# A change to a kernel

A Trainium2 kernel in raw Bass. Each change is traced through the code before it is run; then its result is given, and at the end why.

## The inputs

From the reference program:

~~~python
kernel_name = 'mk_adaln_d1_jaxref_r8_2aa181'
~~~

The reference program's inputs, by name, type and shape:

~~~text
L0_attn_x: float32 [8, 256, 512]
L0_attn_codes_attn: int32 [4, 512, 512]
L0_attn_scales_attn: float32 [4, 512, 8]
L0_attn_codes_gu: int32 [2, 1792, 512]
L0_attn_scales_gu: float32 [2, 1792, 8]
L0_attn_codes_down: int32 [512, 1792]
L0_attn_scales_down: float32 [512, 28]
L0_attn_lora_A_h: float32 [6, 16, 512]
L0_attn_lora_A_down: float32 [16, 1792]
L0_attn_lora_B_attn: float32 [4, 512, 16]
L0_attn_lora_B_gu: float32 [2, 1792, 16]
L0_attn_lora_B_down: float32 [512, 16]
L0_ffn_W_gate: float16 [1792, 512]
L0_ffn_W_up: float16 [1792, 512]
L0_ffn_W_down: float16 [512, 1792]
L0_c: float32 [8, 512]
L0_wmod: float32 [512, 3072]
~~~

## The kernel

This version passes the check below. Parts that the changes do not touch are left out, as marked.

~~~python
import concourse.bass as bass
from concourse import mybir
from contextlib import ExitStack
P = 128
NB, SEQ, H, I, R = 8, 256, 512, 1792, 16
T = NB * SEQ
KT = H // P
MT = I // P
TG, GT = 4, 512
TT = T // P
BLOCK = 64
UNIT = 12 * P
HALF = MT // 2
EPS = 1e-5
SHIFT = [-0.035814154893159866, -3.722414255142212, -0.4697154462337494, -3.2984719276428223,
         -1.0957497358322144, -2.6926143169403076, -1.9447404146194458]
OFFSET = [0.011445658281445503, 0.013174708932638168, 0.15736202895641327, 0.17014329135417938,
          0.338535875082016, 0.3751530349254608, 0.3761288821697235]
LEAD = 0.0039697647687094795
NF = len(SHIFT)
WS = 256.0
MS = 64.0
HS = 1.0 / 16.0
def adaln_kernel(nc, x, codes_attn, scales_attn, codes_gu, scales_gu, codes_down, scales_down,
                 lora_A_h, lora_A_down, lora_B_attn, lora_B_gu, lora_B_down,
                 W_gate, W_up, W_down, cond, wmod, gates_dram, out):
    f32, f16, i32 = mybir.dt.float32, mybir.dt.float16, mybir.dt.int32
# ... lines 28 to 32 left out
    with ctx:
        def sb(name, nbytes):
            return ctx.enter_context(nc.sbuf_tensor(name, [P, nbytes // 4], f32))
        def view(region, at, dt, n):
            size = 2 if dt == f16 else 4
            v = region[:, at // 4:(at + n * size) // 4]
            return v if dt == f32 else v.bitcast(dt)
        def sem(name):
            return ctx.enter_context(nc.semaphore(name))
        HID = sb("hidden_region", HALF * 2 * T * 2)
        X1 = sb("x1_region", TT * 2 * KT * P * 2)
        Z = sb("z_region", TT * H * 4)
        WD = sb("down_weights_region", MT * 2 * H * 2)
        DQ = sb("dequant_region", 5 * UNIT * 4)
        NAT = sb("natural_region", 2 * UNIT * 2)
# ... lines 48 to 63 stand in the diff
        z = view(Z, 0, f32, TT * H).rearrange("p (t n) -> p t n", t=TT)
        hid = view(HID, 0, f16, HALF * 2 * T).rearrange("p (m a n) -> p m a n", m=HALF, a=2)
        hid2 = view(HID, 0, f16, MT * 2 * GT).rearrange("p (m a n) -> p m a n", m=MT, a=2)
        WdT = view(WD, 0, f16, MT * 2 * H).rearrange("p (m a n) -> p m a n", m=MT, a=2)
# ... lines 68 to 70 left out
        acc = view(DQ, 3 * UNIT * 4, f32, 2 * UNIT).rearrange("p (s n) -> p s n", s=2)
        nat = view(NAT, 0, f16, 2 * UNIT).rearrange("p (a n) -> p a n", a=2)
        srow = view(SR, 0, f32, 2 * GT).rearrange("p (s n) -> p s n", s=2)
        A_gu = view(LSH, 0, f16, 2 * H)
        B_dn = view(LSH, 2 * H * 2, f16, H)
        codesZ = view(Z, 0, i32, 2 * UNIT).rearrange("p (s n) -> p s n", s=2)
        codesW = view(WD, 0, i32, 2 * UNIT).rearrange("p (s n) -> p s n", s=2)
        xin = view(Z, 2 * UNIT * 4, f32, 4 * 2 * H).rearrange("p (s j n) -> p s j n", s=4, j=2)
        hmod1 = view(Z, 2 * UNIT * 4 + 4 * 4096, f32, 2 * H).rearrange("p (k n) -> p k n", k=KT)
        WoT = view(HID, 32768, f16, 2 * 4 * H).rearrange("p (a o n) -> p a o n", a=2, o=4)
        M1T = view(HID, 40960, f16, 4 * 2 * H).rearrange("p (k a n) -> p k a n", k=4, a=2)
        qkvS = view(HID, 49152, f16, 2 * 2 * H).rearrange("p (s a n) -> p s a n", s=2, a=2)
        raw_sa = view(HID, 53248, f32, 128).rearrange("p (m t s) -> p m t s", m=4, t=4)
        raw_sg = view(HID, 53760, f32, 224).rearrange("p (g m s) -> p g m s", g=2, m=MT)
        raw_sd = view(HID, 54656, f32, 112).rearrange("p (t m s) -> p t m s", t=4, m=MT)
        sc_o = view(HID, 55104, f32, 32)
        sc_q = view(HID, 55232, f32, 96).rearrange("p (t m s) -> p t m s", t=4, m=3)
        rawA = view(HID, 0, f32, 6 * H + I)
        rawB = view(HID, 19456, f32, 48 * R).rearrange("p (t r) -> p t r", t=48)
        Bst = view(HID, 22528, f16, 48 * 96).rearrange("p (t c) -> p t c", t=48)
        A_at = view(WTR, 0, f16, 4 * H)
        B_at = view(WTR, 4096, f16, 4 * H)
        wm = view(X1, 0, f32, 2 * 4 * H).rearrange("p (s k n) -> p s k n", s=2, k=4)
        rows = view(X1, 16384, f32, 6 * H).rearrange("p (j n) -> p j n", j=6)
# ... lines 95 to 101 stand in the diff
        hmod2 = view(SR, 4096, f32, 2 * H).rearrange("p (k n) -> p k n", k=KT)
        ffn_nat = view(NAT, 0, f16, 2 * UNIT).rearrange("p (s n) -> p s n", s=2)
        F_gu = view(DQ, 0, f16, MT * 2 * H).rearrange("p (m g n) -> p m g n", m=MT, g=2)
        F_d = view(WD, 0, f16, MT * H).rearrange("p (m n) -> p m n", m=MT)
        orow = view(WTR, 0, f32, 2 * H).rearrange("p (s n) -> p s n", s=2)
        gateB = view(WTR, 4096, f32, 2 * H).rearrange("p (s n) -> p s n", s=2)
        bank = [ctx.enter_context(nc.psum_tensor(f"bank{i}", [P, 512], f32)) for i in range(8)]
        gate_bank, up_bank, prep_bank, out_bank = bank[0:2], bank[2:4], bank[4:6], bank[4:6]
        d_bank, ln_bank, fold_bank = bank[0:2], bank[6:8], bank[0:4]
        ffn_gu_bank = bank[2][:, :].bitcast(f16)
        ffn_d_bank = bank[3][:, 0:256].bitcast(f16)
        stack_clear, ident_ready, lora_b_in, lora_a_in, scales_in, cond_in = map(
# ... lines 114 to 129 stand in the diff
        g_done, u_done, silu_done, hid_mul, hid_hi, hid_lo = map(
            sem, ["g_done", "u_done", "silu_done", "hid_mul", "hid_hi", "hid_lo"])
        d_done, z_evac, y_step, x2_done, xg_in = map(
            sem, ["d_done", "z_evac", "y_step", "x2_done", "xg_in"])
        ffn_in = [sem("ffn_in0"), sem("ffn_in1")]
        ffn_T, ffn_gu_out, ffn_d_out = map(sem, ["ffn_T", "ffn_gu_out", "ffn_d_out"])
        gateb_in, o_done, o_mul, out_ready = map(sem, ["gateb_in", "o_done", "o_mul", "out_ready"])
        out_dma = [sem("out_dma0"), sem("out_dma1")]
        def wait(eng, s, value):
            if isinstance(value, int) and value <= 0:
# ... lines 140 to 145 stand in the diff
            def load_x(b):
                if b >= 4:
                    sp.wait_ge(ln_T, b - 3)
# ... lines 149 to 156 stand in the diff
                    src = codes_attn[3, 0:3 * P].rearrange("(t p) n -> p t n", p=P)
                elif q == 1:
                    src = codes_attn[3, 3 * P:4 * P].rearrange("(t p) n -> p t n", p=P)
                else:
                    src = codes_attn[0:3, (q - 2) * P:(q - 1) * P].rearrange("m p n -> p m n")
                n = 1 if q == 1 else 3
                sp.dma_start(codesZ[:, q % 2, 0:n * H].rearrange("p (t n) -> p t n", t=n), src)\
                    .then_inc(codes_in[q % 2], 16)
            def load_mlp(m, p, codes, first):
# ... lines 166 to 169 left out
                sp.dma_start(codes[:, p, 0:2 * H].rearrange("p (g n) -> p g n", g=2),
                             codes_gu[:, bass.ds(m * P, P)].rearrange("g p n -> p g n"))\
                    .then_inc(codes_in[p], 16)
                sp.dma_start(codes[:, p, 2 * H:3 * H].rearrange("p (t n) -> p t n", t=4),
                             codes_down[:, bass.ds(m * P, P)].rearrange("(t p) n -> p t n", p=P))\
                    .then_inc(codes_in[p], 16)
            def load_wmod(n, j):
                if n >= 2:
                    sp.wait_ge(mod_done, n - 1)
                sp.dma_start(wm[:, n % 2], wmod[:, j * H:(j + 1) * H].rearrange("(k p) n -> p k n", p=P))\
# ... lines 180 to 195 stand in the diff
                         scales_down.rearrange("(t p) s -> p t s", p=P)).then_inc(scales_mlp_in, 16)
            load_x(2)
            load_x(3)
            load_attn(4)
            sp.wait_ge(clamp_step, 8)
            sp.dma_start(gates_dram[0], rows[0:NB, 2]).then_inc(gates_out, 16)
            sp.dma_start(gates_dram[1], rows[0:NB, 5]).then_inc(gates_out, 16)
# ... lines 203 to 233 left out
            def store(tg):
                for j in range(4):
                    sp.wait_ge(out_ready, 4 * tg + j + 1)
                    sp.dma_start(out_rows[bass.ds(tg * GT + j * P, P)], orow[:, j % 2]).then_inc(out_dma[j % 2], 16)
            sp.wait_ge(x2_done, TT)
# ... lines 239 to 241 left out
                load_gate(tg + 1)
            store(3)
            sp.wait_ge(out_dma[0], 16 * TT // 2)
            sp.wait_ge(out_dma[1], 16 * TT // 2)
# ... lines 246 to 251 stand in the diff
                               pattern=[[-1, P]], channel_multiplier=1).then_inc(ident_ready, 1)
            def low_a(dst, src):
                pool.tensor_tensor(dst, src, dst, ALU.subtract).then_inc(a_ready, 1)
            def ln_power(c, n):
                pool.wait_ge(ln_var, c + 1)
                pool.tensor_tensor(rstd[:, 0:n], varpe[:, 0:n], minus_half[:, 0:n], ALU.pow).then_inc(ln_rstd, 1)
            def ln_low(L, b, dst, hmod):
                pool.wait_ge(ln_hi, L + 1)
                view4 = dst[:, bass.ds(2 * b, 2)].rearrange("p j a k n -> p a k j n")
                pool.tensor_tensor(view4[:, 1], hmod.rearrange("p k (j n) -> p k j n", j=2), view4[:, 0],
                                   ALU.subtract).then_inc(ln_lo, 1)
            def natural_low(q, p, n):
                pool.wait_ge(nat_hi, q + 1)
                t = n // 3 if n == UNIT else 0
                for c in range(3):
# ... lines 267 to 272 stand in the diff
            def mlp_tile(m, p, slot, finish):
                for tg in range(TG):
                    hidden_low(4 * m + tg, tg % 2, hid[:, slot, :, tg * GT:(tg + 1) * GT])
# ... lines 276 to 302 stand in the diff
            ln_low(6, 6, hT, hmod1)
            ln_low(7, 7, hT, hmod1)
            natural_low(Q0, 0, UNIT)
            with pool.Fori(0, 3) as i:
                mlp_tile(2 * i, 0, 2 * i, True)
                mlp_tile(2 * i + 1, 1, 2 * i + 1, True)
            mlp_tile(6, 0, 6, True)
# ... lines 310 to 320 left out
            with pool.Fori(0, TG) as tg:
                with pool.Fori(0, MT // 2) as i:
                    for s in range(2):
# ... lines 324 to 352 stand in the diff
                     else [0, 3, 4, 5, 6, 7][q])
                act.activation(nat[:, 0, 0:n], acc[:, p, 0:n], ACT.Copy).then_inc(nat_hi, 1)
            def stack(g, bk, n, dst):
                act.wait_ge(lora_T, g + 1)
                act.activation(dst, bk[0:96, 0:n * 64].bitcast(f16).rearrange("p (t n) -> p t n", t=n),
                               ACT.Copy).then_inc(lora_out, 1)
            def prep_high(j, bk, dst, src=None):
                act.wait_ge(prep_done, j + 1)
                act.activation(dst, bk[:, :] if src is None else src(bk), ACT.Copy).then_inc(prep_hi, 1)
# ... lines 362 to 373 left out
            def silu(n, s):
                act.wait_ge(g_done, n + 1)
                wait(act, hid_lo, n - 1)
                return act.activation(srow[:, s], gate_bank[s][:, :], ACT.Silu,
                                      scale=1.0 / WS)
            def hidden_high(n, s, dst):
                act.wait_ge(hid_mul, n + 1)
                act.activation(dst[:, 0], srow[:, s], ACT.Copy).then_inc(hid_hi, 1)
            act.wait_ge(codes_in[0], 16)
            for i in range(NF):
                square(0, 0, i, codesZ, UNIT)
                if i == 1:
# ... lines 386 to 423 stand in the diff
                    stack(3, bank[7], 6, loraM[0:96, 8:14, 0:128])
                if ot == 2:
                    stack(4, bank[6], 8, loraM[0:96, 0:8, 128:256])
                    stack(5, bank[7], 6, loraM[0:96, 8:14, 128:256])
                if ot == 3:
                    stack(6, bank[6], 4, B_dn[0:96].rearrange("p (t n) -> p t n", t=4))
# ... lines 430 to 437 stand in the diff
            def x1_high(tg, k):
                act.wait_ge(x1_done, 4 * tg + k + 1)
                act.activation(x1T[:, 4 * tg:4 * tg + 4, 0, k], bank[k % 2][:, :].rearrange("p (t n) -> p t n", t=4),
# ... lines 441 to 448 stand in the diff
            square(Q0, 0, 2, codesZ, UNIT)
            x1_high(0, 3)
            ln_modulate(4, 4, 0, hT, hmod1)
            x1_high(1, 0)
            square(Q0, 0, 3, codesZ, UNIT)
            x1_high(1, 1)
            ln_modulate(5, 5, 0, hT, hmod1)
            x1_high(1, 2)
# ... lines 457 to 462 stand in the diff
            ln_modulate(7, 7, 0, hT, hmod1)
            x1_high(2, 2)
            square(Q0, 0, 6, codesZ, UNIT)
# ... lines 466 to 473 stand in the diff
            prep_high(J0, prep_bank[0], WT[:, 0, 0, 0])
            square(Q1, 1, 2, codesZ, UNIT)
            x1_high(3, 3)
# ... lines 477 to 508 left out
            mlp_tile(0, 0, 0, True, True, codesZ)
            mlp_tile(1, 1, 1, True, True, codesZ)
            with act.Fori(1, 3) as i:
# ... lines 512 to 519 stand in the diff
                    act.activation(z[:, 2 * b + j], d_bank[j][:, :], ACT.Copy, scale=1.0 / (WS * HS))\
                        .then_inc(z_evac, 1)
            mlp_tile(7, 1, 0, True, True, codesW)
# ... lines 523 to 558 left out
        def _(dve):
            dve.memset(Bst[:, :, :], 0.0).then_inc(stack_clear, 1)
            K = LEAD * WS
            dve.wait_ge(scales_in, 16)
            dve.tensor_scalar(sc_o.rearrange("p (t s) -> p t s", t=4), raw_sa[:, 3], K, None, ALU.mult)
            dve.tensor_scalar(sc_q.rearrange("p t m s -> p m t s"), raw_sa[:, 0:3], K, None, ALU.mult)\
                .then_inc(scales_ready, 1)
            def linear(q, p, codes, scale, n):
                wait(dve, nat_lo, 3 * (q - 1))
                dve.scalar_tensor_tensor(acc[:, p, 0:n].rearrange("p (s c) -> p s c", c=BLOCK),
# ... lines 569 to 577 stand in the diff
                                         ALU.add, ALU.mult).then_inc(sq_used, 1)
            def prep_low(j, bk, dst, hi, src=None):
                dve.wait_ge(prep_hi, j + 1)
                dve.tensor_tensor(dst, bk[:, :] if src is None else src(bk), hi, ALU.subtract).then_inc(prep_evac, 1)
            def ln_statistics(c, tiles):
                n = len(tiles)
                for t in range(n):
                    last = dve.bn_stats(stats[:, t], tiles[t])
                last.then_inc(ln_stat, 1)
                dve.wait_ge(ln_stat, 2 * c + 1)
                for t in range(n):
                    last = dve.bn_aggr(moments[:, t], stats[:, t])
# ... lines 590 to 592 left out
            def ln_normalise(c, L, tiles, dst):
                dve.wait_ge(ln_rstd, c + 1)
                for t in range(len(tiles)):
                    last = dve.tensor_scalar(dst[t], tiles[t], moments[:, t, 0:1], rstd[:, t:t + 1],
                                             ALU.subtract, ALU.mult)
                    if t % 2:
                        last.then_inc(ln_xn, 1)
                dve.wait_ge(ln_xn, L + len(tiles) // 2)
            def x_tiles(c):
                return [xin[:, (2 * c + t // 2) % 4, t % 2] for t in range(4)]
            def ln_first(c):
                for b in (2 * c, 2 * c + 1):
                    dve.wait_ge(x_in[b % 4], 16 * (b // 4 + 1))
# ... lines 606 to 616 stand in the diff
                dve.scalar_tensor_tensor(clamp[0:NB, 1], g, -1.0, g, ALU.mult, ALU.max).then_inc(clamp_step, 1)
                dve.wait_ge(clamp_step, 4 * c + 2)
                dve.tensor_scalar(clamp[0:NB, 1], clamp[0:NB, 1], 0.25, None, ALU.max).then_inc(clamp_step, 1)
                dve.wait_ge(clamp_step, 4 * c + 3)
                dve.scalar_tensor_tensor(g, clamp[0:NB, 0], -1.0, clamp[0:NB, 1], ALU.add, ALU.mult)\
                    .then_inc(clamp_step, 1)
# ... lines 623 to 629 stand in the diff
            dve.tensor_copy(csT.rearrange("p k b -> p (k b)"), bank[7][:, 0:4 * NB]).then_inc(cs_ready, 1)
            product(0, 0, 1, UNIT)
            dve.wait_ge(lora_a_in, 16 * 7)
            dve.tensor_copy(A_at[0:96], rawA[0:96, 0:4 * H]).then_inc(a_hi, 1)
            dve.tensor_copy(A_gu[0:96], rawA[0:96, 4 * H:6 * H]).then_inc(a_hi, 1)
            dve.tensor_copy(loraM[0:96, :, 256:384], rawA[0:96, 6 * H:].rearrange("p (m n) -> p m n", m=MT))\
                .then_inc(a_hi, 1)
# ... lines 637 to 720 stand in the diff
            for k in range(KT):
# ... lines 722 to 729 stand in the diff
            prep_low(J0, prep_bank[0], WT[:, 0, 0, 1], WT[:, 0, 0, 0])
            product(Q1, 1, 1, UNIT)
            x1_low(3, 3)
# ... lines 733 to 818 left out
                    output(tg, j)
            group(0)
            with dve.Fori(1, TG) as tg:
# ... lines 822 to 828 stand in the diff
            last.then_inc(cs_T, 1)
            def lora_transpose(g, bk, t0, n):
# ... lines 831 to 840 stand in the diff
            def three_passes(dst, lhs, rhs, first, end):
                pe.matmul(dst, lhs[0], rhs[0], start=first, stop=False)
                pe.matmul(dst, lhs[0], rhs[1], start=False, stop=False)
                return pe.matmul(dst, lhs[1], rhs[0], start=False, stop=end)
            def prep(j, bk, blocks):
                wait(pe, prep_evac, j - 1)
                for c, (cols, rowf, colf) in enumerate(blocks):
                    dst = bk[:, c * P:(c + 1) * P]
                    pe.matmul(dst, nat[:, 0, cols], ident, start=True, stop=False)
                    pe.matmul(dst, nat[:, 1, cols], ident, start=False, stop=False)
                    last = pe.matmul(dst, rowf, colf, start=False, stop=True)
                last.then_inc(prep_done, 1)
            def prep_wo(q, t, ot):
                prep(ot, prep_bank[ot % 2],
                     [(slice(t * H + o * P, t * H + (o + 1) * P), A_at[0:96, 3 * H + o * P:3 * H + (o + 1) * P],
                       B_at[0:96, 3 * H + ot * P:3 * H + (ot + 1) * P]) for o in range(4)])
            def prep_qkv(ot):
                bk = prep_bank[ot % 2]
                pe.wait_ge(nat_lo, 3 * (3 + ot))
                pe.wait_ge(prep_evac, 3 + ot)
                for m in range(3):
                    pe.matmul(bk[:, :], ident, nat[:, 0, m * H:(m + 1) * H], start=(m == 0), stop=False)
                    pe.matmul(bk[:, :], ident, nat[:, 1, m * H:(m + 1) * H], start=False, stop=False)
                    last = pe.matmul(bk[:, :], B_at[0:96, m * H + ot * P:m * H + (ot + 1) * P],
                                     A_at[0:96, m * H:(m + 1) * H], start=False, stop=(m == 2))
                last.then_inc(prep_done, 1)
            def fold(ot):
# ... lines 868 to 877 stand in the diff
                for k in range(KT):
                    for j in range(2):
                        at = (k % 2) * SEQ + j * P
                        last = pe.transpose(ln_bank[k // 2][:, at:at + P], src[:, j, k * P:(k + 1) * P], identF)
                last.then_inc(ln_T, 1)
            pe.wait_ge(bst_ready, 1)
            pe.wait_ge(bst_hi, 2)
# ... lines 885 to 914 stand in the diff
                    lora_transpose(3, bank[7], 24, 6)
                elif ot == 2:
                    pe.wait_ge(lora_out, 4)
                    lora_transpose(4, bank[6], 30, 8)
                    lora_transpose(5, bank[7], 38, 6)
                else:
                    pe.wait_ge(lora_out, 6)
# ... lines 922 to 929 stand in the diff
            ln_transpose(3, xin[:, 3])
            def prep_mlp(m, p, t):
                j = J0 + 3 * m + t
                pe.wait_ge(nat_lo, 3 * (Q0 + m) + t + 1)
                lm = loraM[:, m]
                if t < 2:
                    blocks = [(slice(t * H + k * P, t * H + (k + 1) * P),
                               A_gu[0:96, t * H + k * P:t * H + (k + 1) * P], lm[0:96, t * P:(t + 1) * P])
                              for k in range(KT)]
                else:
                    blocks = [(slice(2 * H + o * P, 2 * H + (o + 1) * P), lm[0:96, 256:384],
# ... lines 941 to 1090 left out
~~~

## The check

Each version is built for the chip and then run in the instruction-level simulator with its race detector on. The run must end, and the outputs must be finite and agree with the reference within bounds. A version can fail by a data race, a semaphore race, a deadlock, NaN or inf, wrong values, a read of memory that it has not written, or a refusal by the build. The simulator fills memory that was never written with NaN and refuses most reads of bytes that still belong to an earlier tile.

## Change 1, to the kernel above

~~~diff
--- before.py
+++ after.py
@@ -48,16 +48,17 @@
         WTR = sb("weights_region", 2 * 2 * 2 * H * 2)
         SR = sb("scratch_region", 8192)
         LSH = sb("lora_shared_region", (2 * H + H) * 2)
-        CST = sb("constants_region", 512 + 256 + 256 + 512 + 1344 + 192)
+        CST = sb("constants_region", 512 + 3 * 256 + 512 + 1344 + 224)
         identF = view(CST, 0, f32, P)
         ident = view(CST, 512, f16, P)
         identS = view(CST, 768, f16, P)
-        modT = view(CST, 1024, f32, NB * 16).rearrange("p (b c) -> p b c", b=NB)
-        sc_gu = view(CST, 1536, f32, MT * 24).rearrange("p (m s) -> p m s", m=MT)
-        small = view(CST, 2880, f32, 48)
+        identK = view(CST, 1024, f16, P)
+        modT = view(CST, 1280, f32, NB * 16).rearrange("p (b c) -> p b c", b=NB)
+        sc_gu = view(CST, 1792, f32, MT * 24).rearrange("p (m s) -> p m s", m=MT)
+        small = view(CST, 3136, f32, 56)
         stats = small[:, 0:24].rearrange("p (t s) -> p t s", t=4)
         moments = small[:, 24:32].rearrange("p (t s) -> p t s", t=4)
-        varpe, rstd, minus_half = small[:, 32:36], small[:, 36:40], small[:, 40:44]
+        varpe, rstd, minus_half, offset0 = small[:, 32:36], small[:, 36:40], small[:, 40:44], small[:, 44:45]
         def acts(region):
             return view(region, 0, f16, TT * 2 * KT * P).rearrange("p (t a k n) -> p t a k n", t=TT, a=2, k=KT)
         hT, x1T, h2T = acts(HID), acts(X1), acts(X1)
@@ -95,7 +96,6 @@
         clamp = view(X1, 28672, f32, 2 * H).rearrange("p (s n) -> p s n", s=2)
         crow = view(SR, 4096, f32, H)
         csT = view(SR, 6144, f32, 4 * NB).rearrange("p (k b) -> p k b", k=4)
-        mrow = srow
         xr = view(WTR, 0, f32, 2 * H).rearrange("p (j n) -> p j n", j=2)
         gateA = view(WTR, 4096, f32, H)
         xn2 = view(SR, 0, f32, 2 * H).rearrange("p (j n) -> p j n", j=2)
@@ -114,16 +114,16 @@
             sem, ["stack_clear", "ident_ready", "lora_b_in", "lora_a_in", "scales_in", "cond_in"])
         bst_hi, bst_ready, lora_T, lora_out, a_hi, a_ready, scales_ready, scales_mlp_in = map(
             sem, ["bst_hi", "bst_ready", "lora_T", "lora_out", "a_hi", "a_ready", "scales_ready", "scales_mlp_in"])
-        silu_c, cs_T, cs_ready, mod_done, row_done, modT_T, modT_ready, clamp_step, gates_out = map(
-            sem, ["silu_c", "cs_T", "cs_ready", "mod_done", "row_done", "modT_T", "modT_ready",
+        silu_c, cs_T, cs_ready, mod_done, row_done, modT_ready, clamp_step, gates_out = map(
+            sem, ["silu_c", "cs_T", "cs_ready", "mod_done", "row_done", "modT_ready",
                   "clamp_step", "gates_out"])
         wmod_in = [sem("wmod_in0"), sem("wmod_in1")]
         codes_in = [sem("codes_in0"), sem("codes_in1")]
         x_in = [sem(f"x_in{s}") for s in range(4)]
-        sq_ready, lin_done, sq_used, chain, nat_hi, nat_lo = map(
-            sem, ["sq_ready", "lin_done", "sq_used", "chain", "nat_hi", "nat_lo"])
+        sq_ready, lead_sq, lead_sum, lead_done, lin_done, sq_used, nat_hi, nat_lo = map(
+            sem, ["sq_ready", "lead_sq", "lead_sum", "lead_done", "lin_done", "sq_used", "nat_hi", "nat_lo"])
         prep_done, prep_hi, prep_evac = map(sem, ["prep_done", "prep_hi", "prep_evac"])
-        fold_done, m_step, m_hi, m_lo = map(sem, ["fold_done", "m_step", "m_hi", "m_lo"])
+        fold_done, m_hi, m_lo = map(sem, ["fold_done", "m_hi", "m_lo"])
         ln_stat, ln_var, ln_rstd, ln_xn, ln_T, ln_mod, ln_hi, ln_lo = map(
             sem, ["ln_stat", "ln_var", "ln_rstd", "ln_xn", "ln_T", "ln_mod", "ln_hi", "ln_lo"])
         x1_done, x1_hi, x1_lo = map(sem, ["x1_done", "x1_hi", "x1_lo"])
@@ -140,6 +140,12 @@
                 return
             eng.wait_ge(s, value)
         Q0, J0 = 6, 8
+        LEADS = 7
+        def squares(q):
+            if isinstance(q, int) and q <= LEADS:
+                return NF * q - max(q - 1, 0)
+            return NF * q - LEADS
+        CODES_IN = [16, 16, 32, 32, 48, 48, 80, 80]
         block = ctx.enter_context(nc.Block())
         @block.sync
         def _(sp):
@@ -149,8 +155,10 @@
                 sp.dma_start(xin[:, b % 4], x_rows[b * SEQ:(b + 1) * SEQ].rearrange("(j p) n -> p j n", p=P))\
                     .then_inc(x_in[b % 4], 16)
             def slot_free(q):
-                wait(sp, sq_ready, 7 * (q - 1))
-                wait(sp, lin_done, q - 1)
+                if isinstance(q, int) and q < 2:
+                    return
+                sp.wait_ge(sq_ready, squares(q - 1))
+                sp.wait_ge(sq_used, NF * (q - 2) + 1)
             def load_attn(q):
                 slot_free(q)
                 if q == 0:
@@ -180,16 +188,27 @@
                     .then_inc(wmod_in[n % 2], 16)
             sp.dma_start(raw_sa, scales_attn.rearrange("m (t p) s -> p m t s", p=P)).then_inc(scales_in, 16)
             load_attn(0)
+            sp.dma_start(crow[0:NB], cond).then_inc(cond_in, 16)
+            sp.dma_start(rawB[:, 0:16].rearrange("p (m t) r -> p m t r", m=4),
+                         lora_B_attn.rearrange("m (t p) r -> p m t r", p=P)).then_inc(lora_b_in, 16)
+            sp.dma_start(rawB[:, 16:44].rearrange("p (g t) r -> p g t r", g=2),
+                         lora_B_gu.rearrange("g (t p) r -> p g t r", p=P)).then_inc(lora_b_in, 16)
+            sp.dma_start(rawB[:, 44:48], lora_B_down.rearrange("(t p) r -> p t r", p=P)).then_inc(lora_b_in, 16)
+            load_attn(1)
             load_wmod(0, 0)
+            for m in range(6):
+                sp.dma_start(rawA[0:96, m * H:(m + 1) * H], lora_A_h[m].unsqueeze(0).broadcast_to([6, R, H]))\
+                    .then_inc(lora_a_in, 16)
+            sp.dma_start(rawA[0:96, 6 * H:6 * H + I], lora_A_down.unsqueeze(0).broadcast_to([6, R, I]))\
+                .then_inc(lora_a_in, 16)
+            load_wmod(1, 1)
             load_x(0)
             load_x(1)
-            load_attn(1)
-            load_wmod(1, 1)
+            load_attn(2)
             load_wmod(2, 3)
-            load_attn(2)
             load_wmod(3, 4)
+            load_attn(3)
             load_wmod(4, 2)
-            load_attn(3)
             load_wmod(5, 5)
             sp.dma_start(raw_sg, scales_gu.rearrange("g (m p) s -> p g m s", p=P)).then_inc(scales_mlp_in, 16)
             sp.dma_start(raw_sd.rearrange("p t m s -> p t (m s)"),
@@ -246,6 +265,7 @@
         @block.gpsimd
         def _(pool):
             pool.memset(minus_half, -0.5)
+            pool.memset(offset0, OFFSET[0])
             pool.memset(identF, 0.0).then_inc(ident_ready, 1)
             pool.wait_ge(ident_ready, 1)
             pool.affine_select(out=identF, in_=identF, compare_op=ALU.not_equal, fill=1.0, base=0,
@@ -267,6 +287,14 @@
                     part = slice(c * t, (c + 1) * t) if t else slice(c * P, n if c == 2 else (c + 1) * P)
                     pool.tensor_tensor(nat[:, 1, part], acc[:, p, part], nat[:, 0, part], ALU.subtract)\
                         .then_inc(nat_lo, 1)
+            def lead(q, p, scale, n):
+                pool.wait_ge(lead_sq, q)
+                pool.tensor_tensor(acc[:, p, 0:n], acc[:, p, 0:n], offset0.broadcast_to([P, n]), ALU.add)\
+                    .then_inc(lead_sum, 1)
+                pool.wait_ge(lead_sum, q)
+                blocks = acc[:, p, 0:n].rearrange("p (s c) -> p s c", c=BLOCK)
+                pool.tensor_tensor(blocks, blocks, scale.unsqueeze(2).broadcast_to([P, n // BLOCK, BLOCK]),
+                                   ALU.mult).then_inc(lead_done, 1)
             def hidden_low(n, s, dst):
                 pool.wait_ge(hid_hi, n + 1)
                 pool.tensor_tensor(dst[:, 1], srow[:, s], dst[:, 0], ALU.subtract).then_inc(hid_lo, 1)
@@ -276,27 +304,34 @@
                     if finish and tg == 0:
                         natural_low(Q0 + m + 1, 1 - p, UNIT)
             grp = slice(32, 48)
-            ln_power(0, 4)
-            pool.wait_ge(ln_rstd, 1)
+            pool.wait_ge(scales_ready, 1)
+            lead(1, 1, sc_o[:, 24:32], H)
             pool.wait_ge(a_hi, 3)
+            pool.wait_ge(lead_done, 1)
             low_a(A_at[grp], rawA[grp, 0:4 * H])
-            pool.wait_ge(a_ready, 1)
-            natural_low(0, 0, UNIT)
-            pool.wait_ge(nat_lo, 3)
             low_a(A_gu[grp], rawA[grp, 4 * H:6 * H])
             low_a(loraM[grp, :, 256:384], rawA[grp, 6 * H:].rearrange("p (m n) -> p m n", m=MT))
             pool.wait_ge(a_ready, 3)
+            ln_power(0, 4)
+            natural_low(0, 0, UNIT)
+            lead(2, 0, sc_q[:, 0].rearrange("p m s -> p (m s)"), UNIT)
             natural_low(1, 1, H)
+            lead(3, 1, sc_q[:, 1].rearrange("p m s -> p (m s)"), UNIT)
             ln_low(0, 0, hT, hmod1)
             natural_low(2, 0, UNIT)
+            lead(4, 0, sc_q[:, 2].rearrange("p m s -> p (m s)"), UNIT)
             ln_low(1, 1, hT, hmod1)
-            for ot in range(1, 4):
-                natural_low(2 + ot, ot % 2, UNIT)
-                if ot == 3:
-                    ln_power(1, 4)
+            natural_low(3, 1, UNIT)
+            lead(5, 1, sc_q[:, 3].rearrange("p m s -> p (m s)"), UNIT)
+            natural_low(4, 0, UNIT)
+            pool.wait_ge(scales_ready, 2)
+            lead(6, 0, sc_gu[:, 0], UNIT)
+            natural_low(5, 1, UNIT)
+            ln_power(1, 4)
             ln_low(2, 2, hT, hmod1)
             ln_low(3, 3, hT, hmod1)
             ln_power(2, 4)
+            lead(7, 1, sc_gu[:, 1], UNIT)
             ln_low(4, 4, hT, hmod1)
             ln_power(3, 4)
             ln_low(5, 5, hT, hmod1)
@@ -324,29 +359,26 @@
                         hidden_low(4 * MT + tg * MT + 2 * i + s, s, hid2[:, 2 * i + s])
         @block.scalar
         def _(act):
-            act.dma_start(crow[0:NB], cond).then_inc(cond_in, 16)
-            act.dma_start(rawB[:, 0:16].rearrange("p (m t) r -> p m t r", m=4),
-                          lora_B_attn.rearrange("m (t p) r -> p m t r", p=P)).then_inc(lora_b_in, 16)
-            for m in range(6):
-                act.dma_start(rawA[0:96, m * H:(m + 1) * H], lora_A_h[m].unsqueeze(0).broadcast_to([6, R, H]))\
-                    .then_inc(lora_a_in, 16)
-            act.dma_start(rawB[:, 16:44].rearrange("p (g t) r -> p g t r", g=2),
-                          lora_B_gu.rearrange("g (t p) r -> p g t r", p=P)).then_inc(lora_b_in, 16)
-            act.dma_start(rawB[:, 44:48], lora_B_down.rearrange("(t p) r -> p t r", p=P)).then_inc(lora_b_in, 16)
-            act.dma_start(rawA[0:96, 6 * H:6 * H + I], lora_A_down.unsqueeze(0).broadcast_to([6, R, I]))\
-                .then_inc(lora_a_in, 16)
             act.wait_ge(ident_ready, 2)
             act.activation(ident, identF, ACT.Copy).then_inc(ident_ready, 1)
             act.activation(identS, identF, ACT.Copy, scale=WS * HS).then_inc(ident_ready, 1)
+            act.activation(identK, identF, ACT.Copy, scale=3.0 * WS / HS).then_inc(ident_ready, 1)
             act.wait_ge(cond_in, 16)
             act.activation(crow[0:NB], crow[0:NB], ACT.Silu).then_inc(silu_c, 1)
             def square(q, p, i, codes, n):
-                if i == 0:
+                if isinstance(q, int) and 0 < q <= LEADS and i <= 3:
+                    act.wait_ge(sq_used, NF * q + i - 3)
+                elif i == 0:
                     wait(act, sq_used, NF * q)
                 elif i >= 3:
                     act.wait_ge(sq_used, NF * q + i - 2)
                 act.activation(sq[:, i % 3, 0:n], codes[:, p, 0:n], ACT.Square, bias=SHIFT[i], scale=0.25)\
                     .then_inc(sq_ready, 1)
+            def lead_square(q, p, n):
+                act.wait_ge(codes_in[p], CODES_IN[q])
+                wait(act, nat_lo, 3 * (q - 1))
+                act.activation(acc[:, p, 0:n], codesZ[:, p, 0:n], ACT.Square, bias=SHIFT[0], scale=0.25)\
+                    .then_inc(lead_sq, 1)
             def natural_high(q, p, n):
                 act.wait_ge(sq_used, NF * (q + 1))
                 wait(act, prep_done, (J0 + 3 * (q - Q0)) if not isinstance(q, int) or q >= Q0
@@ -386,38 +418,39 @@
                     act.wait_ge(lora_b_in, 48)
                     act.wait_ge(stack_clear, 1)
                     act.activation(Bst[:, :, 0:R], rawB[:, :, :], ACT.Copy, scale=WS).then_inc(bst_hi, 1)
+                if i == 4:
+                    lead_square(1, 1, H)
                 if i == 2:
                     act.activation(Bst[:, :, 32:32 + R], rawB[:, :, :], ACT.Copy, scale=WS).then_inc(bst_hi, 1)
             stack(0, bank[0], 8, B_at[0:96, 0:1024].rearrange("p (t n) -> p t n", t=8))
             stack(1, bank[1], 8, B_at[0:96, 1024:2048].rearrange("p (t n) -> p t n", t=8))
-            act.wait_ge(codes_in[1], 16)
-            square(1, 1, 0, codesZ, H)
-            natural_high(0, 0, UNIT)
             for i in range(1, NF):
                 square(1, 1, i, codesZ, H)
-            act.wait_ge(codes_in[0], 16 * 2)
-            square(2, 0, 0, codesZ, UNIT)
-            for t in range(3):
-                prep_high(t, prep_bank[t % 2], WoT[:, 0, :, t * P:(t + 1) * P],
-                          lambda bk: bk[:, :].rearrange("p (o n) -> p o n", o=4))
-            natural_high(1, 1, H)
+                if i == 2:
+                    natural_high(0, 0, UNIT)
+            lead_square(2, 0, UNIT)
             for ot in range(4):
                 p = ot % 2
-                if ot > 0:
-                    act.wait_ge(codes_in[p], 16 * (ot // 2 + 2))
-                for i in range(1 if ot == 0 else 0, NF):
+                for i in range(1, NF):
                     square(2 + ot, p, i, codesZ, UNIT)
-                    if ot > 0 and i == 0:
+                    if ot == 0 and i < 4:
+                        prep_high(i - 1, prep_bank[(i - 1) % 2], WoT[:, 0, :, (i - 1) * P:i * P],
+                                  lambda bk: bk[:, :].rearrange("p (o n) -> p o n", o=4))
+                    if ot == 0 and i == 3:
+                        natural_high(1, 1, H)
+                    if ot > 0 and i == 1:
                         natural_high(1 + ot, 1 - p, UNIT)
-                    if ot == 1 and i == 1:
+                    if ot == 1 and i == 2:
                         ln_modulate(1, 1, 0, hT, hmod1)
-                    if i == 3 and ot == 0:
+                    if i == 4:
+                        lead_square(3 + ot, 1 - p, UNIT)
+                    if i == 5 and ot == 0:
                         prep_high(3, prep_bank[1], WoT[:, 0, :, 3 * P:4 * P],
                                   lambda bk: bk[:, :].rearrange("p (o n) -> p o n", o=4))
-                    elif i == 3:
+                    elif i == 4:
                         prep_high(3 + ot, prep_bank[1 - p], qkvS[:, 1 - p, 0])
                 if ot == 0:
-                    act.wait_ge(modT_ready, 1)
+                    act.wait_ge(modT_ready, 4)
                     ln_modulate(0, 0, 0, hT, hmod1)
                 if ot == 1:
                     stack(2, bank[6], 8, loraM[0:96, 0:8, 0:128])
@@ -430,8 +463,9 @@
             natural_high(5, 1, UNIT)
             prep_high(7, prep_bank[1], qkvS[:, 1, 0])
             for ht in range(KT):
-                act.wait_ge(m_step, ht + 1)
-                act.activation(M1T[:, ht, 0], mrow[:, ht % 2], ACT.Copy).then_inc(m_hi, 1)
+                act.wait_ge(fold_done, ht + 1)
+                act.activation(M1T[:, ht, 0], fold_bank[ht][:, :], ACT.Copy, scale=MS / (3.0 * WS * WS))\
+                    .then_inc(m_hi, 1)
             ln_modulate(2, 2, 0, hT, hmod1)
             ln_modulate(3, 3, 0, hT, hmod1)
             act.wait_ge(gates_out, 32)
@@ -441,8 +475,6 @@
                                ACT.Copy, scale=1.0 / MS).then_inc(x1_hi, 1)
             Q1 = Q0 + 1
             x1_high(0, 0)
-            act.wait_ge(codes_in[0], 48 + 32)
-            square(Q0, 0, 0, codesZ, UNIT)
             x1_high(0, 1)
             square(Q0, 0, 1, codesZ, UNIT)
             x1_high(0, 2)
@@ -457,6 +489,7 @@
             square(Q0, 0, 4, codesZ, UNIT)
             x1_high(1, 3)
             ln_modulate(6, 6, 0, hT, hmod1)
+            lead_square(Q1, 1, UNIT)
             x1_high(2, 0)
             square(Q0, 0, 5, codesZ, UNIT)
             x1_high(2, 1)
@@ -466,8 +499,6 @@
             x1_high(2, 3)
             natural_high(Q0, 0, UNIT)
             x1_high(3, 0)
-            act.wait_ge(codes_in[1], 48 + 32)
-            square(Q1, 1, 0, codesZ, UNIT)
             x1_high(3, 1)
             square(Q1, 1, 1, codesZ, UNIT)
             x1_high(3, 2)
@@ -512,8 +543,8 @@
                 mlp_tile(2 * i, 0, 2 * i, True, True, codesZ)
                 mlp_tile(2 * i + 1, 1, 2 * i + 1, True, True, codesZ)
             mlp_tile(6, 0, 6, True, True, codesZ)
-            act.wait_ge(sq_ready, NF * (Q0 + 9))
-            act.wait_ge(lin_done, Q0 + 9)
+            act.wait_ge(sq_ready, squares(Q0 + 9))
+            act.wait_ge(lin_done, Q0 + 9 - LEADS)
             with act.Fori(0, NB) as b:
                 for j in range(2):
                     act.wait_ge(d_done, 2 * b + j + 1)
@@ -569,9 +600,15 @@
                                          codes[:, p, 0:n].rearrange("p (s c) -> p s c", c=BLOCK), -7.0,
                                          scale.unsqueeze(2).broadcast_to([P, n // BLOCK, BLOCK]),
                                          ALU.add, ALU.mult).then_inc(lin_done, 1)
-                dve.wait_ge(lin_done, q + 1)
+                dve.wait_ge(lin_done, q + 1 if isinstance(q, int) and q == 0 else q + 1 - LEADS)
             def product(q, p, i, n):
-                dve.wait_ge(sq_ready, NF * q + i + 1)
+                if i == 0 and isinstance(q, int) and 0 < q <= LEADS:
+                    dve.wait_ge(lead_done, q)
+                    dve.scalar_tensor_tensor(acc[:, p, 0:n], codesZ[:, p, 0:n], -7.0, acc[:, p, 0:n],
+                                             ALU.add, ALU.mult).then_inc(sq_used, 1)
+                    return
+                lead = 1 if isinstance(q, int) and 0 < q <= LEADS else 0
+                dve.wait_ge(sq_ready, squares(q) + i + 1 - lead)
                 if i > 0:
                     dve.wait_ge(sq_used, NF * q + i)
                 dve.scalar_tensor_tensor(acc[:, p, 0:n], sq[:, i % 3, 0:n], OFFSET[i], acc[:, p, 0:n],
@@ -606,11 +643,7 @@
                 ln_statistics(c, x_tiles(c))
             def mod_row(n, j):
                 dve.wait_ge(mod_done, n + 1)
-                src = ln_bank[n % 2][0:NB, :]
-                if j in (1, 4):
-                    dve.tensor_scalar(rows[0:NB, j], src, 1.0, None, ALU.add).then_inc(row_done, 1)
-                else:
-                    dve.tensor_copy(rows[0:NB, j], src).then_inc(row_done, 1)
+                dve.tensor_copy(rows[0:NB, j], ln_bank[n % 2][0:NB, :]).then_inc(row_done, 1)
             def clamp_gate(c, j):
                 g = rows[0:NB, j]
                 dve.tensor_scalar(clamp[0:NB, 0], g, 0.0, 2.0, ALU.is_ge, ALU.mult).then_inc(clamp_step, 1)
@@ -623,7 +656,7 @@
                 dve.wait_ge(clamp_step, 4 * c + 4)
             wo_view = lambda bk: bk[:, :].rearrange("p (o n) -> p o n", o=4)
             dve.wait_ge(scales_ready, 1)
-            dve.wait_ge(codes_in[0], 16)
+            dve.wait_ge(codes_in[0], CODES_IN[0])
             linear(0, 0, codesZ, sc_o[:, 0:24], UNIT)
             product(0, 0, 0, UNIT)
             dve.wait_ge(cs_T, 1)
@@ -637,84 +670,64 @@
             dve.wait_ge(bst_hi, 1)
             dve.scalar_tensor_tensor(Bst[:, :, 64:64 + R], rawB[:, :, :], WS, Bst[:, :, 0:R], ALU.mult, ALU.subtract)\
                 .then_inc(bst_ready, 1)
-            product(0, 0, 2, UNIT)
-            ln_first(0)
-            product(0, 0, 3, UNIT)
-            ln_normalise(0, 0, x_tiles(0), x_tiles(0))
-            mod_row(0, 0)
-            product(0, 0, 4, UNIT)
-            product(0, 0, 5, UNIT)
-            mod_row(1, 1)
-            product(0, 0, 6, UNIT)
-            dve.wait_ge(codes_in[1], 16)
-            linear(1, 1, codesZ, sc_o[:, 24:32], H)
+            for i in range(2, NF):
+                product(0, 0, i, UNIT)
             for i in range(NF):
                 product(1, 1, i, H)
-            mod_row(2, 3)
-            dve.wait_ge(codes_in[0], 16 * 2)
-            linear(2, 0, codesZ, sc_q[:, 0].rearrange("p m s -> p (m s)"), UNIT)
-            for t in range(3):
-                prep_low(t, prep_bank[t % 2], WoT[:, 1, :, t * P:(t + 1) * P], WoT[:, 0, :, t * P:(t + 1) * P], wo_view)
+            ln_first(0)
             for ot in range(4):
                 p = ot % 2
-                if ot > 0:
-                    dve.wait_ge(codes_in[p], 16 * (ot // 2 + 2))
-                    linear(2 + ot, p, codesZ, sc_q[:, ot].rearrange("p m s -> p (m s)"), UNIT)
                 for i in range(NF):
                     product(2 + ot, p, i, UNIT)
-                    if i == 1 and ot == 0:
-                        mod_row(3, 4)
+                    if ot == 0 and i in (0, 1, 2):
+                        prep_low(i, prep_bank[i % 2], WoT[:, 1, :, i * P:(i + 1) * P],
+                                 WoT[:, 0, :, i * P:(i + 1) * P], wo_view)
+                    if ot == 0 and i == 1:
+                        dve.wait_ge(mod_done, 4)
+                        src = bank[3][:, 0:NB * 16].rearrange("p (g h c b) -> p h g c b", g=2, h=2, b=NB)
+                        dst = modT.rearrange("p b (g h c) -> p h g c b", g=2, h=2)
+                        for g in range(2):
+                            dve.tensor_copy(dst[:, 0, g], src[:, 0, g]).then_inc(modT_ready, 1)
+                            dve.tensor_scalar(dst[:, 1, g], src[:, 1, g], 1.0, None, ALU.add).then_inc(modT_ready, 1)
+                    if ot == 0 and i == 2:
+                        ln_normalise(0, 0, x_tiles(0), x_tiles(0))
+                    if i == 3 and ot == 0:
+                        prep_low(3, prep_bank[1], WoT[:, 1, :, 3 * P:4 * P], WoT[:, 0, :, 3 * P:4 * P], wo_view)
+                    elif i == 3:
+                        prep_low(3 + ot, prep_bank[1 - p], qkvS[:, 1 - p, 1], qkvS[:, 1 - p, 0])
                     if i == 4 and ot == 0:
                         mod_row(4, 2)
                     if i == 5 and ot == 0:
                         mod_row(5, 5)
-                    if i == 5 and ot == 0:
-                        dve.wait_ge(modT_T, 1)
-                        dve.tensor_copy(modT, bank[3][:, 0:NB * 16].rearrange("p (c b) -> p b c", b=NB))\
-                            .then_inc(modT_ready, 1)
-                    if i == 3 and ot == 0:
-                        prep_low(3, prep_bank[1], WoT[:, 1, :, 3 * P:4 * P], WoT[:, 0, :, 3 * P:4 * P], wo_view)
-                    elif i == 3:
-                        prep_low(3 + ot, prep_bank[1 - p], qkvS[:, 1 - p, 1], qkvS[:, 1 - p, 0])
                 if ot == 1:
-                    dve.wait_ge(row_done, 6)
+                    dve.wait_ge(row_done, 2)
                     clamp_gate(0, 2)
                     clamp_gate(1, 5)
+                    dve.wait_ge(scales_mlp_in, 32)
+                    dve.tensor_scalar(sc_gu[:, :, 0:16].rearrange("p m (g s) -> p g m s", g=2), raw_sg, K, None,
+                                      ALU.mult)
+                    dve.tensor_scalar(sc_gu[:, :, 16:24].rearrange("p m (t s) -> p t m s", t=4), raw_sd, K, None,
+                                      ALU.mult).then_inc(scales_ready, 1)
             ln_first(1)
-            dve.wait_ge(scales_mlp_in, 32)
-            dve.tensor_scalar(sc_gu[:, :, 0:16].rearrange("p m (g s) -> p g m s", g=2), raw_sg, K, None, ALU.mult)
-            dve.tensor_scalar(sc_gu[:, :, 16:24].rearrange("p m (t s) -> p t m s", t=4), raw_sd, K, None,
-                              ALU.mult).then_inc(scales_ready, 1)
+            prep_low(7, prep_bank[1], qkvS[:, 1, 1], qkvS[:, 1, 0])
             ln_normalise(1, 2, x_tiles(1), x_tiles(1))
-            prep_low(7, prep_bank[1], qkvS[:, 1, 1], qkvS[:, 1, 0])
             for ht in range(KT):
-                dve.wait_ge(fold_done, 1)
-                if ht >= 2:
-                    dve.wait_ge(m_lo, ht - 1)
-                dve.tensor_scalar(mrow[:, ht % 2], fold_bank[ht][:, :], MS / (3.0 * WS * WS), None, ALU.mult)\
-                    .then_inc(chain, 1)
-                dve.wait_ge(chain, ht + 1)
-                blk = mrow[:, ht % 2, ht * P:(ht + 1) * P]
-                dve.scalar_tensor_tensor(blk, identF, MS, blk, ALU.mult, ALU.add).then_inc(m_step, 1)
                 dve.wait_ge(m_hi, ht + 1)
-                dve.tensor_tensor(M1T[:, ht, 1], mrow[:, ht % 2], M1T[:, ht, 0], ALU.subtract).then_inc(m_lo, 1)
+                dve.scalar_tensor_tensor(M1T[:, ht, 1], fold_bank[ht][:, :], MS / (3.0 * WS * WS), M1T[:, ht, 0],
+                                         ALU.mult, ALU.subtract).then_inc(m_lo, 1)
             def x1_low(tg, k):
                 dve.wait_ge(x1_hi, 4 * tg + k + 1)
                 dve.scalar_tensor_tensor(x1T[:, 4 * tg:4 * tg + 4, 1, k],
                                          bank[k % 2][:, :].rearrange("p (t n) -> p t n", t=4), 1.0 / MS,
                                          x1T[:, 4 * tg:4 * tg + 4, 0, k], ALU.mult, ALU.subtract).then_inc(x1_lo, 1)
             Q1 = Q0 + 1
-            dve.wait_ge(scales_ready, 2)
             for tg in range(2):
                 x1_low(tg, 0)
                 ln_first(2 + tg)
                 x1_low(tg, 1)
                 ln_normalise(2 + tg, 4 + 2 * tg, x_tiles(2 + tg), x_tiles(2 + tg))
                 x1_low(tg, 2)
-                if tg == 0:
-                    dve.wait_ge(codes_in[0], 48 + 32)
-                    linear(Q0, 0, codesZ, sc_gu[:, 0], UNIT)
-                else:
+                if tg == 1:
                     product(Q0, 0, 1, UNIT)
                 x1_low(tg, 3)
                 product(Q0, 0, 2 * tg, UNIT)
@@ -722,8 +735,6 @@
                 x1_low(2, k)
                 product(Q0, 0, 3 + k, UNIT)
             x1_low(3, 0)
-            dve.wait_ge(codes_in[1], 48 + 32)
-            linear(Q1, 1, codesZ, sc_gu[:, 1], UNIT)
             x1_low(3, 1)
             product(Q1, 1, 0, UNIT)
             x1_low(3, 2)
@@ -822,7 +833,7 @@
                 group(tg)
         @block.tensor
         def _(pe):
-            pe.wait_ge(ident_ready, 4)
+            pe.wait_ge(ident_ready, 5)
             pe.wait_ge(silu_c, 1)
             for k in range(KT):
                 last = pe.transpose(bank[7][:, k * NB:(k + 1) * NB], crow[0:NB, k * P:(k + 1) * P], identF[0:NB, 0:NB])
@@ -831,10 +842,16 @@
                 for t in range(n):
                     last = pe.transpose(bk[0:96, t * 64:(t + 1) * 64].bitcast(f16), Bst[:, t0 + t], ident)
                 last.then_inc(lora_T, 1)
+            def mod_columns(n):
+                pe.wait_ge(wmod_in[n % 2], 16 * (n // 2 + 1))
+                for c in range(KT):
+                    for k in range(KT):
+                        at = (4 * n + c) * NB
+                        last = pe.matmul(bank[3][:, at:at + NB], wm[:, n % 2, k, c * P:(c + 1) * P], csT[:, k],
+                                         start=(k == 0), stop=(k == 3))
+                last.then_inc(mod_done, 1)
             def mod_rows(n):
                 pe.wait_ge(wmod_in[n % 2], 16 * (n // 2 + 1))
-                if n >= 2:
-                    pe.wait_ge(row_done, n - 1)
                 for k in range(KT):
                     last = pe.matmul(ln_bank[n % 2][0:NB, :], csT[:, k], wm[:, n % 2, k], start=(k == 0), stop=(k == 3))
                 last.then_inc(mod_done, 1)
@@ -868,10 +885,12 @@
                 pe.wait_ge(prep_evac, 5 + ot)
                 for ht in range(KT):
                     cols = slice(ht * P, (ht + 1) * P)
+                    if ot == 3:
+                        pe.matmul(fold_bank[ht][:, cols], identS, identK, start=False, stop=False)
                     last = three_passes(fold_bank[ht][:, :], [qkvS[:, ot % 2, 0, cols], qkvS[:, ot % 2, 1, cols]],
                                         [WoT[:, 0, ot], WoT[:, 1, ot]], ot == 0, ot == 3)
-                if ot == 3:
-                    last.then_inc(fold_done, 1)
+                    if ot == 3:
+                        last.then_inc(fold_done, 1)
             def ln_transpose(L, src):
                 pe.wait_ge(ln_xn, L + 1)
                 wait(pe, ln_mod, L)
@@ -885,30 +904,24 @@
             lora_transpose(0, bank[0], 0, 8)
             lora_transpose(1, bank[1], 8, 8)
             pe.wait_ge(cs_ready, 1)
-            mod_rows(0)
-            mod_rows(1)
+            mod_columns(0)
+            mod_columns(1)
+            mod_columns(2)
+            mod_columns(3)
+            mod_rows(4)
+            mod_rows(5)
             pe.wait_ge(lora_out, 2)
             pe.wait_ge(a_ready, 1)
             pe.wait_ge(nat_lo, 3)
-            for t in range(2):
+            for t in range(3):
                 prep_wo(0, t, t)
-            mod_rows(2)
-            prep_wo(0, 2, 2)
             pe.wait_ge(nat_lo, 6)
             prep_wo(1, 0, 3)
-            mod_rows(3)
-            pe.wait_ge(row_done, 4)
-            for c, j in enumerate([0, 1, 3, 4]):
-                for k in range(KT):
-                    at = (4 * c + k) * NB
-                    last = pe.transpose(bank[3][:, at:at + NB], rows[0:NB, j, k * P:(k + 1) * P], identF[0:NB, 0:NB])
-            last.then_inc(modT_T, 1)
-            mod_rows(4)
-            mod_rows(5)
             for ot in range(4):
                 if ot == 0:
-                    pe.wait_ge(row_done, 6)
+                    pe.wait_ge(row_done, 2)
                     ln_transpose(0, xin[:, 0])
+                    ln_transpose(1, xin[:, 1])
                 elif ot == 1:
                     pe.wait_ge(ln_mod, 2)
                     lora_transpose(2, bank[6], 16, 8)
@@ -922,8 +935,7 @@
                     lora_transpose(6, bank[6], 44, 4)
                 prep_qkv(ot)
                 if ot == 0:
-                    ln_transpose(1, xin[:, 1])
-                    pe.wait_ge(modT_ready, 1)
+                    pe.wait_ge(modT_ready, 4)
                 fold(ot)
             pe.wait_ge(lora_out, 7)
             ln_transpose(2, xin[:, 2])
~~~

### Trace

1. Hunks in order.
 - Constants: CST grows by identK, offset0 and padding; modT, sc_gu and small shift.
 - `mrow` is dropped.
 - Semaphores: modT_T, chain and m_step go; lead_sq, lead_sum and lead_done come.
 - `squares`, `LEADS = 7` and `CODES_IN` are added.
 - `slot_free` is rewritten, the sp load order changes, and the act loads move to sp.
 - pool: `offset0`, `lead`, and a new order of ln_power, ln_low, natural_low and lead.
 - act: identK, `square` waits, `lead_square`, a reordered tile loop, and M1T high read from fold_bank.
 - act x1 part: square i=0 is replaced by one `lead_square(Q1, 1, UNIT)`.
 - dve: `linear` and `product` counts, plain copies in mod_row, modT read from bank[3], the M1T low part, and removed linears.
 - pe: `mod_columns`, the identK matmul in `fold`, fold_done per ht, and ln_transpose(1) earlier.

2. Space. Regions: HID 57344, X1 32768, Z 32768, WD 28672, DQ 30720, NAT 6144, WTR 8192, SR 8192, LSH 3072, CST 3360. The sum is 211232 bytes against about 208 KiB. It fits. Inside CST: modT 1280..1792, sc_gu 1792..3136, small 3136..3360. No overlap. Semaphores: three out, three in.

3. Square counts. Tile 0 gives 7 sq_ready, tiles 1 to 7 give 6 each. `squares(2)`=13, `squares(7)`=43, and `squares(8)`=56-7=49=7+42. `squares(Q0 + 9)`=98, which equals 7·15-7. lin_done at that wait is 15-7=8: tile 0 and tiles 8 to 14. A symbolic q-1=7 would give 42 instead of 43, but the load_mlp calls after the attention loads are left out, so this stays open.

4. sq slots. Square(q,1) writes slot 1, last used by (q-1, i=4), whose product brings sq_used to 7q-2. The wait is `NF * q + i - 3` = 7q-2. For i=3 it is 7q, matching (q-1, 6). For i=4 it is 7q+2, matching (q, 1). `if ... i <= 3` and `elif i >= 3` close the ring.

5. acc and codes. `lead_square(q)` overwrites acc[p] of tile q-2 after `wait(act, nat_lo, 3 * (q - 1))`, that is after natural_low(q-2). Codes of tile q-2 are freed by all its squares plus product 0 (`NF * (q - 2) + 1`). The arithmetic (c-7)·((sq+OFFSET0)·scale) equals the old order. Ordered.

6. modT and fold values. `mod_columns` fills columns (4n+c)·8 of bank[3], n = 0..3 for j = 0, 1, 3, 4. The view `(g h c b)` has n = 2g+h, so h=1 is the scale pair, which gets +1. The groups run one after another, so each start clears only finished groups' written bits, which the Trainium skill's PSUM page says leaves their data intact. identS·identK is 16·12288 = 196608 = 3·WS², and times MS/(3·WS²) that is MS. 12288 is exact in fp16. The act read of bank ht and the pe write of bank ht+1 are in different banks; dve reads after m_hi. Good.

7. ln_modulate(0) writes within bytes 0..4096 of rawA. Pool runs `ln_power(0, 4)` only after `pool.wait_ge(a_ready, 3)`, and ln_rstd leads through dve and pe to act. Ordered.

8. Tiles 0 to 2 by hand, for progress. lead_square(1) sits at tile 0, i=4; pool lead(1) needs it and scales_ready 1; dve product(1,0) needs lead_done 1. Then ln_first(0), ln_power(0), natural_low(0), nat_lo 3, lead_square(2), lead(2), product(2,0). On pe, mod_rows(5) needs load_wmod(5), behind load_attn(3), which wants sq_ready 13 and sq_used 8; neither needs pe beyond the stacks. prep_low(3) at dve i=3 needs act's prep_high(3) at i=5, whose square waits for sq_used 17 = product(2,2). It moves.

9. Tiles 3 to 6. natural_low(2), lead(4), ln_low(1) on pool: act gives natural_high(2) at i=1, ln_modulate(1) at i=2, lead_square(4) at i=4. Pool's ln_low(0) stands before lead(4). ln_transpose(1) needs ln_mod 1 from act's ln_modulate(0), which needs ln_transpose(0) and modT_ready 4. lead_square(6) wants codes_in[0] at 80; the sp lines that load MLP tile 0 are left out, so their place is not judged.

10. Tile 7. Does pool's lead(7) get its square in time? Pool's printed order is:
 `ln_power(2, 4)`
 `lead(7, 1, sc_gu[:, 1], UNIT)`
 `ln_low(4, 4, hT, hmod1)`
 `ln_power(3, 4)`
lead(7) begins with `pool.wait_ge(lead_sq, q)`, q=7. lead_sq rises once per lead_square: q=1, then 2, then 3 to 6 in the ot loop, so 6. The seventh is only `lead_square(Q1, 1, UNIT)` in act, and it stands after `ln_modulate(6, 6, 0, hT, hmod1)`.

11. What does ln_modulate(6) need? It handles the transpose of block 6. pe's `ln_transpose(L, src)` has `pe.wait_ge(ln_xn, L + 1)`, so 7. ln_xn is raised twice per `ln_normalise`: c=0 to 2 give 6. The seventh comes from `ln_normalise(2 + tg, 4 + 2 * tg, ...)` at tg=1, that is c=3, which begins `dve.wait_ge(ln_rstd, c + 1)` = 4. The fourth ln_rstd is pool's `ln_power(3, 4)`, behind lead(7).

12. The ring: pool lead(7) waits for act lead_square(7); act is held at ln_modulate(6); that needs ln_T 7, pe ln_xn 7, dve ln_rstd 4, pool ln_power(3), queued behind lead(7). The body of ln_modulate is left out, yet it consumes ln_T's bank data and so must wait for that transpose. A second, shorter ring is likely: hmod1 is one buffer, and ln_modulate(5) would have to follow ln_low(4), also behind lead(7). Each queue issues in order, so no schedule avoids it.

13. Remaining places. Dropping `dve.wait_ge(scales_ready, 2)` is covered by pool's own wait and lead_done 6. `offset0` is written by pool before its own use, and `pool.wait_ge(ident_ready, 1)` on the later memset of identF covers that write.

14. Weighing: the counts, buffers, values and space hold on the printed lines; the hidden sp order is open. The ring in step 12 is met on every schedule, before any output is stored. The forecast is a hang.

Verdict before the run: it deadlocks (chance of passing: 4 in 100).

### Result

The version failed with a data race.

~~~text
PsumBankConflict: PSUM bank conflict (core 0): DVE READ(bank5) and the earlier Activation READ(bank5) both use PSUM bank 5, partitions 0-31, and nothing orders them: the earlier instruction is Activation instruction #36 and engine DVE is only synchronized with Activation instructions through #34.
Prior Instruction I-916 : ACT Activation wait:S[prep_done]>=4 out=[dt.float16@hidden_region_set+16768:[[28672, 128], [512, 4], [1, 128]]] in=[dt.float32@bank5_set:[[512, 128], [1, 512]], 0, 1, 0] func=ActivationFunctionType.Copy  update:S[prep_hi]++1
Current Instruction I-2147 : DVE TensorTensor wait:S[prep_hi]>=4 out=[dt.float16@hidden_region_set+18816:[[28672, 128], [512, 4], [1, 128]]] in=[dt.float32@bank5_set:[[512, 128], [1, 512]], dt.float16@hidden_region_set+16768:[[28672, 128], [512, 4], [1, 128]]] op=AluOpType.subtract  update:S[prep_evac]++1
~~~

## Trying a fix

DVE I-2147 is `prep_low(3)`: it waits for prep_hi 4 and reads bank5. Activation I-916, #36, is `prep_high(3)` at ot=0, i=5. The change moved that special case to `i == 5 and ot == 0` but the other branch to `elif i == 4`, which is also true at ot=0. An extra `prep_high(3)`, #34, supplies prep_hi 4 one square earlier, so DVE is ordered only behind #34, and every later prep_hi count is one early. The general branch must exclude ot=0. The ring of steps 10 to 12 also stands: pool's `lead(7)` must follow `ln_power(3, 4)` and, since hmod1 is likely guarded, `ln_low(5)`. Step 3's symbolic `squares(7)` is 42 instead of 43; waiting there for product `NF * (q - 1)` covers the last square, should the left-out calls pass a loop value.

~~~diff
--- before.py
+++ after.py
@@ -159,5 +159,5 @@
                     return
                 sp.wait_ge(sq_ready, squares(q - 1))
-                sp.wait_ge(sq_used, NF * (q - 2) + 1)
+                sp.wait_ge(sq_used, NF * (q - 2) + 1 if isinstance(q, int) else NF * (q - 1))
             def load_attn(q):
                 slot_free(q)
@@ -332,8 +332,8 @@
             ln_low(3, 3, hT, hmod1)
             ln_power(2, 4)
-            lead(7, 1, sc_gu[:, 1], UNIT)
             ln_low(4, 4, hT, hmod1)
             ln_power(3, 4)
             ln_low(5, 5, hT, hmod1)
+            lead(7, 1, sc_gu[:, 1], UNIT)
             ln_low(6, 6, hT, hmod1)
             ln_low(7, 7, hT, hmod1)
@@ -448,5 +448,5 @@
                         prep_high(3, prep_bank[1], WoT[:, 0, :, 3 * P:4 * P],
                                   lambda bk: bk[:, :].rearrange("p (o n) -> p o n", o=4))
-                    elif i == 4:
+                    elif i == 4 and ot > 0:
                         prep_high(3 + ot, prep_bank[1 - p], qkvS[:, 1 - p, 0])
                 if ot == 0:
~~~

Each prep index now raises prep_hi once, so `prep_low(3)` waits for the Activation read it races with. Pool reaches `ln_power(3, 4)` without tile 7's square, and `lead_square(Q1, 1, UNIT)` then finds its consumer in order. The stronger slot wait needs only products of a tile already loaded. The open risk is the left-out load order for `lead_square(6)`, and the left-out MLP counts, where a further hang or race may be hidden. Success is somewhat more likely than not. Chance of passing: 60 in 100.

The patched version passed the check.

The pass confirms the three hunks together, though not on a chip. The `elif` hunk cures the reported race. "must follow" is too strong: an earlier `lead_square(Q1, 1, UNIT)` could also open the ring. The slot hunk rests on a guess at the left-out `load_mlp` calls and was not tested alone. If q is symbolic there, from q=9 it waits for all the products of tile q-2, where all its squares and its first product were enough.

## Why change 1 failed

The rule in the code: a counted wait proves that a step is done only if the other increments that can arrive before that step cannot make up the count without it. `prep_low(j)` takes count j + 1 as proof that `prep_high(j)` has read its bank and written its half. Before the change both arms tested `i == 3`, so `elif` skipped `ot == 0`.

The second fault's rule: in queues that issue in order, no wait may depend on work queued behind it. Before the change no `lead` stood in front of `ln_power(3, 4)`.

A run on the chip could go wrong too. The Trainium skill's PSUM page measures ScalarE and VectorE reads that overlap in time on one bank and quadrant as `PSUM_COLLISION`, mostly with wrong data, and the high half could be read before it is written.

The trace in hindsight. Step 8 went wrong: "act's prep_high(3) at i=5" took only the `if` arm and assumed the `elif` stayed closed at `ot=0`. Writing out `ot=0, i=4` would have shown a second call with the same j. Step 14's claim that the counts hold is false for that reason.

The ring of steps 10 to 12 follows from the printed queue order if `ln_modulate(6)` waits for its transpose, but its body is left out and no run showed that hang; the race comes earlier. The patched version lacks the ring, with `lead(7, ...)` after `ln_power(3, 4)` and `ln_low(5, ...)`.

Step 3 left the symbolic 42 against 43 open. Whether q=8 is symbolic is not printed, and no run settled it. The patched version keeps the `sq_ready` wait and, for a symbolic q, raises the `sq_used` wait to `NF * (q - 1)`, which is 49 at q=8 and so covers the last square of tile 6.

To carry over. When an edit gives the arms of an `if`/`elif` different loop indices, list which arm fires on every trip and recount the increments of each semaphore they raise against the waiting engine's thresholds.
